# A change to a kernel

A Trainium2 kernel in raw Bass for eight cores. Each change is traced through the code before it is run; then its result is given, and at the end why.

## The inputs

From the reference program:

~~~python
kernel_name = 'mk_seq_postln_d1_jaxref_2048_784d1f'
def setup_inputs(seed: int = 0):
    np.random.seed(seed)
    _w = jnp.asarray
    def _L0_attn_setup():
        import jax, jax.numpy as jnp
        import numpy as np
        NUM_HEADS = 16
        HEAD_DIM = 128
        key = jax.random.key(seed)
        x = jax.random.normal(key, (2, 2048, 2048), dtype=jnp.float32)
        return {'x': x}
    _L0_attn_in = _L0_attn_setup()
    def _L0_ffn_setup():
        import jax, jax.numpy as jnp
        import numpy as np
        from jax import lax
        H = 2048
        I = 1408
        E = 16
        TOP_K = 6
        IS = 2 * I
        def _swiglu(x, w13_, w2_):
            gu = x @ w13_.T
            g, u = jnp.split(gu, 2, axis=-1)
            return jax.nn.silu(g) * u @ w2_.T
        key = jax.random.key(seed)
        ks = jax.random.split(key, 6)
        return {'hidden_states': jax.random.normal(ks[0], (1, 2048, H), jnp.float32), 'gate_w': jax.random.normal(ks[1], (E, H), jnp.float32) * 0.02, 'w13': jax.random.normal(ks[2], (E, 2 * I, H), jnp.float32) * 0.02, 'w2': jax.random.normal(ks[3], (E, H, I), jnp.float32) * 0.02, 'sw13': jax.random.normal(ks[4], (2 * IS, H), jnp.float32) * 0.02, 'sw2': jax.random.normal(ks[5], (H, IS), jnp.float32) * 0.02}
    _L0_ffn_in = _L0_ffn_setup()
    _d = {
        "L0_attn_x": _L0_attn_in["x"],
        "L0_ffn_gate_w": _L0_ffn_in["gate_w"],
        "L0_ffn_w13": _L0_ffn_in["w13"],
        "L0_ffn_w2": _L0_ffn_in["w2"],
        "L0_ffn_sw13": _L0_ffn_in["sw13"],
        "L0_ffn_sw2": _L0_ffn_in["sw2"],
    }
    _x0 = _d["L0_attn_x"]
    _d["L0_attn_x"] = jax.random.normal(jax.random.fold_in(jax.random.key(seed), 1), (4, 2048, 2048), dtype=_x0.dtype)
    del _x0
    return _d
~~~

## The kernel

This version passes the check below. Parts that the changes do not touch are left out, as marked.

~~~python
import numpy as np
import ml_dtypes
import concourse.bass as bass
import concourse.mybir as mybir
from concourse import bacc
from concourse.bass_utils import run_bass_kernel_spmd
F32 = mybir.dt.float32
BF16 = mybir.dt.bfloat16
I32 = mybir.dt.int32
I16 = mybir.dt.int16
U32 = mybir.dt.uint32
U8 = mybir.dt.uint8
AF = mybir.ActivationFunctionType
ALU = mybir.AluOpType
AX = mybir.AxisListType
B = 4
L = 2048
H = 2048
NH = 16
NT = 8
NE = 16
IC = 11
SCALE = 1.0 / float(np.sqrt(128.0))
CBIG = 1.0e30
CAP = 1024
TORD = [0, 4, 1, 5, 2, 6, 3, 7]
N_LIST = [16, 14, 12, 10, 8, 6, 4, 2]
SEQ = [0, 7, 1, 6, 2, 5, 3, 4]
STEPS = 8 * NH
LAG = 6
VW = 130
JORD = [x for i in range(11) for x in (i, 11 + i)]
SJORD = [x for i in range(22) for x in (i, 22 + i)]
def build_program(nc):
    d_xmy = nc.dram_tensor("xmy", [1024, H], F32, kind="ExternalInput").ap()
    d_xv = nc.dram_tensor("xv", [NH, 128, L], F32, kind="ExternalInput").ap()
    d_xk = nc.dram_tensor("xk", [NH, 128, L], F32, kind="ExternalInput").ap()
    d_w13 = nc.dram_tensor("w13t", [NE, 11, 128, 4096], F32, kind="ExternalInput").ap()
    d_sw13 = nc.dram_tensor("sw13t", [22, 128, 4096], F32, kind="ExternalInput").ap()
    d_w2 = nc.dram_tensor("w2t", [NE, 4, 128, IC * 512], F32, kind="ExternalInput").ap()
    d_sw2 = nc.dram_tensor("sw2t", [8, 128, IC * 512], F32, kind="ExternalInput").ap()
    d_gw = nc.dram_tensor("gwt", [16, 128, 16], F32, kind="ExternalInput").ap()
    d_id = nc.dram_tensor("identb", [128, 128], BF16, kind="ExternalInput").ap()
    d_mask = nc.dram_tensor("maskb", [128, 256], BF16, kind="ExternalInput").ap()
    d_one = nc.dram_tensor("onesb", [128, 128], BF16, kind="ExternalInput").ap()
    d_lts = nc.dram_tensor("ltsm", [128, 128], BF16, kind="ExternalInput").ap()
    d_gcon = nc.dram_tensor("gcon", [128, 48], F32, kind="ExternalInput").ap()
    d_tokid = nc.dram_tensor("tokid", [128, 8], I32, kind="ExternalInput").ap()
    d_out = nc.dram_tensor("out", [1024, H], F32, kind="ExternalOutput").ap()
    d_x1 = nc.dram_tensor("x1rows", [1024, H], BF16, kind="Internal").ap()
    d_list = nc.dram_tensor("toklist", [128 * 128, 1], I32, kind="Internal").ap()
    d_ybase = nc.dram_tensor("ybase", [128, NE * 32], F32, kind="ExternalInput").ap()
    d_y = nc.dram_tensor("yrows", [2 * CAP, H], BF16, kind="Internal").ap()
    d_yaddr = nc.dram_tensor("yaddr", [1, NE * 32], I32, kind="Internal").ap()
    y_bytes = d_y.bitcast(U8).rearrange("r c -> (r c)")
    from contextlib import ExitStack
    with ExitStack() as ctx:
        def sb(name, cols, dt):
            return ctx.enter_context(nc.sbuf_tensor(name, [128, cols], dt))
        def sem(name):
            return ctx.enter_context(nc.semaphore(name))
        stream = sb("stream", NT * H, F32)
        xt = sb("xt", NT * H, BF16)
        arena = sb("arena", 25600, BF16)
        wbufs = [sb(f"wb{i}", 4096, BF16) for i in range(4)]
        wsbufs = [sb(f"ws{i}", IC * 512, BF16) for i in range(2)]
        idb = sb("idb", 128, BF16)
        oneb = sb("oneb", 128, BF16)
        ltsb = sb("ltsb", 128, BF16)
        maskb = sb("maskb_sb", 256, BF16)
        sgs = [sb("sg0", 512, F32), sb("sg1", 512, F32)]
        comb = sb("comb", NT * 16, F32)
        cidx = sb("cidx", NT * 16, I32)
        tlist = sb("tlist", 128, I32)
        ridx = sb("ridx", NT * 6, I32)
        nreg = sb("nreg", NE * 10, I16)
        gcon = sb("gconb", 48, F32)
        tokid = sb("tokidb", 8, I32)
        stv = sb("stat", 96, F32)
        ps_big = ctx.enter_context(nc.psum_tensor("pb_big", [128, 2048], F32))
        ps_small = ctx.enter_context(nc.psum_tensor("pb_small", [128, 1024], F32))
        pbth = [ctx.enter_context(nc.psum_tensor(f"pbt{i}", [128, 1024], BF16)) for i in "AB"]
        pbs = [ps_big[:, 512 * i:512 * i + 512] for i in range(4)]
        pbs += [ps_small[:, 512 * i:512 * i + 512] for i in range(2)]
        pb4, pb5 = pbs[4], pbs[5]
        s_xin = [sem(f"s_xin{i}") for i in range(NT)]
        s_const = sem("s_const")
        s_constc = sem("s_constc")
# ... lines 89 to 101 left out
        s_pvev = sem("s_pvev")
        s_xt = sem("s_xt")
        s_sq = sem("s_sq")
        s_var = sem("s_var")
        s_std = sem("s_std")
        s_ln = sem("s_ln")
# ... lines 108 to 119 left out
        s_xr = [sem(f"s_xr{i}") for i in range(4)]
        s_tr = [sem("s_tr0"), sem("s_tr1")]
        s_trev = [sem("s_trev0"), sem("s_trev1")]
        s_m1g = sem("s_m1g")
        s_m1u = sem("s_m1u")
        s_silu = sem("s_silu")
        s_mul = sem("s_mul")
        s_m2 = sem("s_m2")
        s_m2ev = [sem("s_m2ev0"), sem("s_m2ev1")]
        s_y = [sem(f"s_y{i}") for i in range(8)]
        s_cb = [sem(f"s_cb{i}") for i in range(3)]
        s_cbz = sem("s_cbz")
        s_addr = sem("s_addr")
        s_yz = sem("s_yz")
        s_zero = sem("s_zero")
        s_addrd = sem("s_addrd")
        s_comb = sem("s_comb")
        def ar(off, n):
            return arena[:, off:off + n]
        VB = [xt[:, 2080 * i:2080 * i + 16 * VW] for i in range(3)]
        KTB = [ar(15360 + 2048 * i, 2048) for i in range(2)]
        KIN = [wbufs[i][:].bitcast(F32) for i in range(2)]
        VIN = [wbufs[2 + i][:].bitcast(F32) for i in range(2)]
        IDT, ONE = idb[:], oneb[:]
        def units(i):
            ncols = N_LIST[SEQ[i % 8]] * 128
            return [(0, 1024), (1024, ncols)] if i % 2 == 0 else [(0, ncols)]
        def unit_no(i, u):
            return 3 * (i // 2) + (u if i % 2 == 0 else 2)
        def s_psum(i):
            return ps_big if i % 2 == 0 else ps_small
        def p_buf(i):
            r = i // 2 % 3
            return xt[:, 6240 + 2048 * r:8288 + 2048 * r] if i % 2 == 0 else xt[:, 12384 + 1024 * r:13408 + 1024 * r]
        def pt_buf(i):
            r = i // 2 % 5
            return ar(2048 * r, 2048) if i % 2 == 0 else ar(10240 + 1024 * r, 1024)
        def pt_use(i):
            return 16 * (i // 10 + 1)
        def o_psum(i):
            return pbth[i % 2][:].bitcast(F32)
        def junk(n):
            return ar(16384, H) if n == 0 else ar(0, H)
        XR0, CB0, H0 = 0, 8192, 14336
        GWS = ar(H0 + 11008, 256)
        def scratch(off, cols):
            return ar(H0 + 4096 + 2 * off, 2 * cols).bitcast(F32)
        def st_tile(tt):
            return stream[:, tt * H:(tt + 1) * H]
        def x1r(tt):
            return ar(tt * H, H) if tt < 7 else wsbufs[1][:, 0:H]
        def xrow(t):
            return ar(XR0 + (t % 4) * H, H)
        def yslot(i):
            return ar(CB0 + i * 512, 512)
        def cbuf(t):
            return ar(CB0 + (t % 3) * H, H)
        def hcol(k, half):
            return ar(H0 + k * 1024 + half * 512, 512)
        def m1_no(e, k):
            return 22 + e * 11 + k
        def m2_bank(n):
            return pbs[n % 6][:, 0:512]
        def turn_after(g, i):
            return 3 * g + i if i < 3 and 3 * g + i < 8 else None
        def m2_no(e, g, i):
            return 64 + e * 32 + g * 8 + i
        def xr_use(e, t):
            return 2 * e + t // 4 + 1
        def cb_use(e, t):
            return (8 * e + t) // 3 + 1
        def cslot(e, t):
            return (8 * e + t) % 3
        with nc.Block() as block:
            @block.sync
            def _(E):
                def load_k(h):
                    if h >= 2:
                        E.wait_ge(s_kcast, h - 1)
                    E.dma_start(out=KIN[h % 2], in_=d_xk[h]).then_inc(s_kin[h % 2], 16)
                def load_v(h):
                    if h >= 2:
                        E.wait_ge(s_vcast, h - 1)
                    E.dma_start(out=VIN[h % 2], in_=d_xv[h]).then_inc(s_vin[h % 2], 16)
# ... lines 204 to 207 left out
                for i in range(STEPS):
# ... lines 209 to 218 left out
                    if h == 0:
                        tt = SEQ[idx]
                        E.dma_start(out=st_tile(tt), in_=d_xmy[tt * 128:(tt + 1) * 128, :]).then_inc(s_xin[tt], 16)
                E.wait_ge(s_fill, 1)
                E.dma_start(out=d_list.rearrange("(p c) o -> p (c o)", p=128), in_=tlist[:]
# ... lines 224 to 231 left out
                E.wait_ge(s_addr, 1)
                E.dma_start(out=d_yaddr, in_=scratch(1280, 512)[0:1, :].bitcast(I32)).then_inc(s_addrd, 16)
                E.wait_ge(s_zero, 1)
                for a in range(2 * CAP // 128):
                    E.dma_start(out=d_y[a * 128:(a + 1) * 128, :], in_=xrow(3)).then_inc(s_yz, 16)
                E.wait_ge(s_ids, 16 * 48)
                E.dma_start(out=tlist[:], in_=d_list.rearrange("(p c) o -> p (c o)", p=128)
                            ).then_inc(s_list, 16)
                E.wait_ge(s_addrd, 16)
                for e in range(NE):
                    if e > 1:
                        E.wait_ge(s_comb, 8 * (e - 1))
                    for g in range(4):
                        n0 = e * 32 + g * 8
                        regs = [E.alloc_register(f"yaddr{n0 + i}") for i in range(8)]
                        E.load(regs, d_yaddr[0:1, n0:n0 + 8])
                        at = [E.snap(r, donate=True) for r in regs]
                        for i in range(8):
                            n = m2_no(e, g, i)
                            rows = y_bytes[bass.ds(at[i], 128 * 2 * H)].rearrange("(p c) -> p c", p=128)
                            E.wait_ge(s_m2ev[n % 2], n // 2 + 1)
                            E.dma_start(out=rows[:, 0:1024], in_=yslot(i).bitcast(U8),
                                        bounds_check="skip_entire_dma").then_inc(s_y[i], 16)
                        for r in regs:
                            E.free_register(r)
                for idx, tt in enumerate(SEQ):
                    E.wait_ge(s_ln, NT + idx + 1)
                    E.dma_start(out=d_out[tt * 128:(tt + 1) * 128, :], in_=st_tile(tt)
                                ).then_inc(s_out, 16)
                E.wait_ge(s_out, 16 * NT)
            @block.gpsimd
            def _(E):
                def cast_k(h):
                    E.wait_ge(s_kin[h % 2], 16 * (h // 2 + 1))
                    if h >= 2:
                        E.wait_ge(s_qk, 12 * (h - 1))
                    E.tensor_copy(KTB[h % 2], KIN[h % 2]).then_inc(s_kcast, 1)
                def cast_v(h):
                    E.wait_ge(s_vin[h % 2], 16 * (h // 2 + 1))
                    if h >= 3:
                        E.wait_ge(s_pv, 8 * (h - 2))
                    E.tensor_copy(VB[h % 3].rearrange("p (kt d) -> p kt d", d=VW)[:, :, 0:128],
                                  VIN[h % 2].rearrange("p (kt d) -> p kt d", d=128)).then_inc(s_vcast, 1)
                def load_w13(j):
                    if j >= 22 + NE * 11:
                        return
                    if j >= 4:
                        E.wait_ge(s_m1u, j - 3)
                    src = d_sw13[j] if j < 22 else d_w13[(j - 22) // 11, (j - 22) % 11]
                    E.dma_start(out=wbufs[j % 4][:], in_=src).then_inc(s_w13[j % 4], 16)
                def load_w2(wj):
                    if wj >= 8 + NE * 4:
                        return
                    if wj >= 2:
                        E.wait_ge(s_m2, 8 * (wj - 1))
                    src = d_sw2[wj] if wj < 8 else d_w2[(wj - 8) // 4, (wj - 8) % 4]
                    E.dma_start(out=wsbufs[wj % 2][:], in_=src).then_inc(s_w2[wj % 2], 16)
                def fetch_rows(e, t):
                    if e >= NE:
                        return
                    if t >= 4:
                        E.wait_ge(s_tr[1], 8 * e + t - 3)
                    elif e > 0:
                        E.wait_ge(s_tr[1], 8 * e + t - 3)
                    E.indirect_dma_start(
                        out=xrow(t), out_offset=None, in_=d_x1,
                        in_offset=bass.IndirectOffsetOnAxis(
                            ap=tlist[:, e * 8 + t:e * 8 + t + 1].bitcast(U32), axis=0),
                        bounds_check=last_row, oob_is_err=False).then_inc(s_xr[t % 4], 16)
                def fetch_y(e, t):
                    if e < 0:
                        return
                    if t == 0:
                        for i in range(8):
                            E.wait_ge(s_y[i], 16 * 4 * (e + 1))
                    if 8 * e + t >= 3:
                        E.wait_ge(s_comb, 8 * e + t - 2)
                    E.indirect_dma_start(
                        out=ar(CB0 + cslot(e, t) * H, H), out_offset=None, in_=d_y,
                        in_offset=bass.IndirectOffsetOnAxis(
                            ap=cidx[:, t * 16 + e:t * 16 + e + 1].bitcast(U32), axis=0),
                        bounds_check=last_y, oob_is_err=False).then_inc(s_cb[cslot(e, t)], 16)
                last_row, last_y, last_id = (E.alloc_register(n) for n in ("last_row", "last_y", "last_id"))
                E.reg_mov(last_row, 1023)
                E.reg_mov(last_y, 2 * CAP - 1)
                E.reg_mov(last_id, 128 * 128 - 1)
                for h in range(NH):
                    cast_k(h)
                    cast_v(h)
                    if h == 1:
                        E.dma_start(out=GWS.rearrange("p (a b) -> p a b", b=16),
                                    in_=d_gw.rearrange("a p b -> p a b")).then_inc(s_gw, 16)
                E.wait_ge(s_kcast, NH)
                E.wait_ge(s_vcast, NH)
                E.wait_ge(s_pv, STEPS)
                for j in range(2):
                    load_w13(j)
                E.wait_ge(s_xt, 16 * NT)
                for j in range(2, 4):
                    load_w13(j)
                load_w2(0)
                for j in range(11):
                    load_w13(j + 4)
                    if j == 5:
                        E.wait_ge(s_x1, 16 * NT)
                        load_w2(1)
                    if j == 2:
                        E.wait_ge(s_idx, 1)
                        E.wait_ge(s_filled, 16)
                    if j >= 3:
                        for n in range(6 * (j - 3), 6 * (j - 2)):
                            tt, r = divmod(n, 6)
                            E.indirect_dma_start(
                                out=d_list, out_offset=bass.IndirectOffsetOnAxis(
                                    ap=ridx[:, n:n + 1].bitcast(U32), axis=0),
                                in_=tokid[:, tt:tt + 1], in_offset=None,
                                bounds_check=last_id, oob_is_err=False).then_inc(s_ids, 16)
                for wj in range(4):
                    load_w2(wj + 2)
                for j in range(11, 22):
                    load_w13(j + 4)
                    if j == 13:
                        E.wait_ge(s_list, 16)
                        E.wait_ge(s_x1, 16 * NT)
                        E.wait_ge(s_yz, 16 * (2 * CAP // 128))
                        for t in range(4):
                            fetch_rows(0, t)
# ... lines 359 to 363 left out
                E.wait_ge(s_cbz, 1)
                for e in range(NE):
                    for k in range(11):
                        load_w13(m1_no(e, k) + 4)
                        if k == 1:
                            for t in range(3):
                                fetch_y(e - 1, t)
                        elif 4 <= k <= 8:
                            fetch_y(e - 1, k - 1)
                        if k in (2, 3, 9, 10):
                            fetch_rows(e + 1, {2: 0, 3: 1, 9: 2, 10: 3}[k])
                    for g in range(4):
                        if g < 2:
                            for t in ((4, 5, 6), (7,))[g]:
                                fetch_rows(e + 1, t)
                        load_w2(8 + e * 4 + g + 2)
                for t in range(8):
                    fetch_y(NE - 1, t)
            @block.tensor
            def _(E):
                def scores(i):
                    h, idx = divmod(i, 8)
                    ncols = N_LIST[SEQ[idx]] * 128
                    for u, (lo, hi) in enumerate(units(i)):
                        n = unit_no(i, u)
                        if n >= 3:
                            E.wait_ge(s_exp, n - 2)
                        last = hi == ncols
                        for c in range(lo, hi, 512):
                            w = min(512, hi - c)
                            ins = E.matmul(s_psum(i)[:, c:c + w], KTB[h % 2][:, ncols - 128:ncols],
                                           KTB[h % 2][:, c:c + w], start=True, stop=not (last and c + w == hi))
                        if last:
                            ins = E.matmul(s_psum(i)[:, ncols - 256:ncols], IDT, maskb[:], start=False, stop=True)
                        ins.then_inc(s_qk, 1)
                def values(i):
                    h, idx = divmod(i, 8)
                    N = N_LIST[SEQ[idx]]
                    E.wait_ge(s_pt[i % 10], pt_use(i))
                    if i >= 2:
                        E.wait_ge(s_pvev, i - 1)
                    for kt in range(N):
                        ins = E.matmul(o_psum(i)[:, 0:129], pt_buf(i)[:, kt * 128:(kt + 1) * 128],
                                       VB[h % 3][:, kt * VW:kt * VW + 129],
                                       start=(kt == 0), stop=(kt == N - 1))
                    ins.then_inc(s_pv, 1)
# ... lines 410 to 423 left out
                E.wait_ge(s_gw, 16)
                E.wait_ge(s_xt, 16 * NT)
                for hc in range(16):
                    for tt in range(NT):
# ... lines 428 to 433 left out
                def positions():
                    mask = ar(H0 + 10752, 128)
                    E.wait_ge(s_msk, 1)
                    E.matmul(pb5[:, 0:128], ltsb[:], mask, start=True, stop=False, skip_group_check=True)
                    for t in range(NT):
                        for t2 in range(t + 1, NT):
                            E.matmul(pb5[:, t2 * 16:(t2 + 1) * 16], ONE, mask[:, t * 16:(t + 1) * 16],
                                     start=False, stop=False, skip_group_check=True)
                    for t in range(NT):
                        ins = E.matmul(pb5[:, 128:144], ONE, mask[:, t * 16:(t + 1) * 16],
                                       start=False, stop=(t == NT - 1), skip_group_check=True)
                    ins.then_inc(s_pos, 1)
# ... lines 446 to 474 left out
                def turn_rows(e, t):
                    if e >= NE:
                        return
                    E.wait_ge(s_xr[t % 4], 16 * xr_use(e, t))
                    for b in range(2):
                        if 8 * e + t > 0:
                            E.wait_ge(s_trev[b], 8 * e + t)
                        for q in range(8):
                            hc = 8 * b + q
                            ins = E.transpose(pbth[b][:, q * 128:(q + 1) * 128],
                                              xrow(t)[:, hc * 128:(hc + 1) * 128], IDT)
                        ins.then_inc(s_tr[b], 1)
                def shared_m2(ihalf):
                    E.wait_ge(s_mul, 11 * (ihalf + 1))
                    if ihalf == 0:
                        E.wait_ge(s_idx, 1)
                    for wj in range(4 * ihalf, 4 * ihalf + 4):
                        E.wait_ge(s_w2[wj % 2], 16 * (wj // 2 + 1))
                        for tt in range(NT):
                            m2(wj * 8 + tt, wj, tt, None)
                            if wj >= 4 and turn_after(wj - 4, tt) is not None:
                                turn_rows(0, turn_after(wj - 4, tt))
                    for b in range(2):
                        E.wait_ge(s_m2ev[b], 16 * (ihalf + 1))
# ... lines 499 to 531 left out
            def _(E):
# ... lines 533 to 536 left out
                def peak(i):
                    for u, (lo, hi) in enumerate(units(i)):
                        E.wait_ge(s_qk, unit_no(i, u) + 1)
                        c = i % 8 + 16 * u
                        E.reduce_max(stv[:, c:c + 1], s_psum(i)[:, lo:hi], axis=AX.X, negate=True)
                def shift(i):
                    dst, first = stv[:, 8 + i % 8:9 + i % 8], stv[:, i % 8:i % 8 + 1]
                    if i % 2 == 0:
                        ins = E.tensor_scalar(dst, first, stv[:, 16 + i % 8:17 + i % 8], SCALE,
                                              op0=ALU.min, op1=ALU.mult)
                    else:
                        ins = E.tensor_scalar(dst, first, SCALE, None, op0=ALU.mult)
                    ins.then_inc(s_max, 1)
                def total(j):
                    E.wait_ge(s_pv, j + 1)
                    E.reciprocal(stv[:, 24 + j % 8:25 + j % 8], o_psum(j)[:, 128:129])
                def add_out(j):
                    h, idx = divmod(j, 8)
                    s = SEQ[idx]
                    if h == 0:
                        E.wait_ge(s_xin[s], 16)
                    dst = stream[:, s * H + h * 128: s * H + (h + 1) * 128]
                    E.scalar_tensor_tensor(out=dst, in0=o_psum(j)[:, 0:128], scalar=stv[:, 24 + j % 8:25 + j % 8],
                                           in1=dst, op0=ALU.mult, op1=ALU.add).then_inc(s_pvev, 1)
                def ln_sum(idx):
                    E.reduce_sum(stv[:, 32 + idx:33 + idx], st_tile(SEQ[idx]), axis=AX.X)
                def ln_stats(n, g):
                    c = 4 * g
                    E.wait_ge(s_sq, NT * n + 4 * (g + 1))
                    E.drain()
                    mean, var, t = stv[:, 48 + c:52 + c], stv[:, 56 + c:60 + c], stv[:, 64 + c:68 + c]
                    rstd, nb = stv[:, 72 + c:76 + c], stv[:, 80 + c:84 + c]
                    E.tensor_scalar(mean, stv[:, 32 + c:36 + c], 1.0 / H, None, op0=ALU.mult)
                    E.tensor_scalar(var, stv[:, 40 + c:44 + c], 1.0 / H, None, op0=ALU.mult)
                    E.drain()
                    E.tensor_mul(t, mean, mean)
                    E.drain()
                    E.tensor_sub(var, var, t)
                    E.drain()
                    E.tensor_scalar(var, var, 1e-5, None, op0=ALU.add)
                    E.drain().then_inc(s_var, 1)
                    E.wait_ge(s_std, 2 * n + g + 1)
                    E.reciprocal(rstd, stv[:, 88 + c:92 + c])
                    E.drain()
                    E.tensor_mul(t, rstd, rstd)
                    E.drain()
                    E.tensor_mul(t, t, var)
                    E.drain()
                    E.tensor_scalar(t, t, -0.5, 1.5, op0=ALU.mult, op1=ALU.add)
                    E.drain()
                    E.tensor_mul(rstd, rstd, t)
                    E.drain()
                    E.scalar_tensor_tensor(out=nb, in0=mean, scalar=-1.0, in1=rstd, op0=ALU.mult, op1=ALU.mult)
                    E.drain()
                for i in range(STEPS + LAG + 1):
                    j = i - LAG - 1
                    if i < STEPS:
                        peak(i)
                    if j >= 0:
                        total(j)
                    E.drain()
                    if i < STEPS:
                        shift(i)
                    if j >= 0:
                        add_out(j)
                    if STEPS - 8 <= j < STEPS - 4:
                        E.drain()
                        ln_sum(j - STEPS + 8)
                for g in range(2):
                    if g == 1:
# ... lines 607 to 609 left out
                    for idx in range(4 * g, 4 * g + 4):
                        tt = SEQ[idx]
                        E.tensor_scalar(x1r(tt), st_tile(tt), stv[:, 48 + idx:49 + idx], stv[:, 72 + idx:73 + idx],
                                        op0=ALU.subtract, op1=ALU.mult).then_inc(s_cast, 1)
                def te(ap):
                    return ap.rearrange("p (t e) -> p t e", e=16)
                def over_e(ap):
                    return ap.unsqueeze(2).to_broadcast([128, 8, 16])
                def over_t(ap):
                    return ap.unsqueeze(1).to_broadcast([128, 8, 16])
                lg, ex, mk, cc = (scratch(128 * i, 128) for i in range(4))
# ... lines 621 to 625 left out
                def choose():
                    E.wait_ge(s_gmm, 1)
                    E.reduce_max(ml, te(pb4[:, 0:128]), axis=AX.X)
                    E.drain()
                    E.tensor_tensor(te(lg), te(pb4[:, 0:128]), over_e(ml), op=ALU.subtract)
                    E.drain().then_inc(s_gmx, 1)
                    E.wait_ge(s_gexp, 1)
                    for tt in range(NT):
                        E.max(out=m8[:, tt * 8:(tt + 1) * 8], in_=ex[:, tt * 16:(tt + 1) * 16])
                    E.drain()
                    for tt in range(NT):
                        E.max_index(out=i8[:, tt * 8:(tt + 1) * 8], in_max=m8[:, tt * 8:(tt + 1) * 8],
                                    in_values=ex[:, tt * 16:(tt + 1) * 16])
                    E.drain()
                    E.tensor_copy(i8f, i8)
                    E.drain()
                    E.tensor_tensor(
                        hot.rearrange("p (t r e) -> p t r e", t=8, r=6),
                        i8f.rearrange("p (t r) -> p t r", r=8)[:, :, 0:6].unsqueeze(3).to_broadcast([128, 8, 6, 16]),
                        gcon[:, 0:16].unsqueeze(1).unsqueeze(1).to_broadcast([128, 8, 6, 16]), op=ALU.is_equal)
                    E.drain()
                    E.reduce_sum(te(mk), hot.rearrange("p (t r e) -> p t e r", t=8, r=6), axis=AX.X)
                    E.drain()
                    E.tensor_copy(maskb, mk).then_inc(s_msk, 1)
                    E.tensor_mul(cc, ex, mk)
                    E.reduce_sum(den, te(ex), axis=AX.X)
                    E.drain()
                    E.reduce_sum(tsum, te(cc), axis=AX.X)
                    E.drain()
                    E.scalar_tensor_tensor(out=den, in0=den, scalar=1e-20, in1=tsum, op0=ALU.mult, op1=ALU.add)
                    E.drain()
                    E.reciprocal(den, den)
                    E.drain()
                    E.tensor_tensor(te(comb[:]), te(cc), over_e(den), op=ALU.mult)
# ... lines 660 to 662 left out
                def place():
# ... lines 664 to 672 left out
                    E.drain()
                    E.tensor_tensor(nb, pb5[:, 128:144], na, op=ALU.subtract)
                    E.tensor_scalar(nd, na, -1.0, 512.0, op0=ALU.mult, op1=ALU.add)
                    E.tensor_tensor(te(ge), te(pos), over_t(na), op=ALU.is_ge)
                    E.drain()
                    E.tensor_tensor(te(ge), te(ge), over_t(nd), op=ALU.mult)
                    E.drain()
                    E.tensor_add(cp, pos, ge)
                    E.drain()
                    E.tensor_copy(cpi, cp)
                    E.tensor_tensor(te(cp), te(cp), over_t(gcon[:, 16:32]), op=ALU.add)
                    E.tensor_scalar(ge, mk, -32768.0, 32768.0, op0=ALU.mult, op1=ALU.add)
                    E.drain()
                    E.tensor_add(cidx[:], cp, ge)
                    E.tensor_scalar(pos.bitcast(I32), cpi, 127, 7, op0=ALU.bitwise_and,
                                    op1=ALU.logical_shift_left)
                    E.drain()
                    E.tensor_scalar(cpi, cpi, 7, None, op0=ALU.logical_shift_right)
                    E.drain()
                    E.tensor_tensor(cp, pos.bitcast(I32), cpi, op=ALU.add)
                    E.drain()
                    E.tensor_tensor(te(cp), te(cp), over_t(gcon[:, 32:48]), op=ALU.add)
                    E.drain()
                    E.tensor_tensor(
                        prod.rearrange("p (t r e) -> p t r e", t=8, r=6),
                        hot.rearrange("p (t r e) -> p t r e", t=8, r=6),
                        te(cp).unsqueeze(2).to_broadcast([128, 8, 6, 16]), op=ALU.mult)
                    E.drain()
                    E.reduce_sum(pos[:, 0:48], prod.rearrange("p (a e) -> p a e", e=16), axis=AX.X)
                    E.drain()
                    E.tensor_copy(ridx[:], pos[:, 0:48])
# ... lines 704 to 719 left out
                def mul(j):
                    k = j if j < 11 else (j - 11) % 11
                    E.wait_ge(s_m1u, j + 1)
                    E.wait_ge(s_silu, j + 1)
                    for half in range(2):
                        ins = E.tensor_mul(hcol(k, half), sgs[half][:], pbs[2 + half][:, 0:512])
                    ins.then_inc(s_mul, 1)
                def shared_ev(wj):
                    q, hb = divmod(wj, 2)
                    for tt in range(NT):
                        n = wj * 8 + tt
                        c0 = tt * H + (q % 2) * 1024 + hb * 512
                        dst = stream[:, c0:c0 + 512]
                        E.wait_ge(s_m2, n + 1)
                        E.scalar_tensor_tensor(out=dst, in0=m2_bank(n), scalar=1.0, in1=dst,
                                               op0=ALU.mult, op1=ALU.add).then_inc(s_m2ev[n % 2], 1)
                        if wj >= 4 and turn_after(wj - 4, tt) is not None:
                            turned(0, turn_after(wj - 4, tt))
                def turned(e, t):
                    if e >= NE:
                        return
                    E.wait_ge(s_tr[0], 8 * e + t + 1)
                    E.tensor_copy(xt[:].rearrange("p (hc c) -> p hc c", hc=16)[:, 0:8, t * 128:(t + 1) * 128],
                                  pbth[0][:].rearrange("p (a b) -> p a b", a=8)).then_inc(s_trev[0], 1)
                def combine(e, t):
                    if e < 0:
                        return
                    E.wait_ge(s_cb[cslot(e, t)], 16 * cb_use(e, t))
                    E.scalar_tensor_tensor(out=st_tile(t), in0=ar(CB0 + cslot(e, t) * H, H),
                                           scalar=comb[:, t * 16 + e:t * 16 + e + 1], in1=st_tile(t),
                                           op0=ALU.mult, op1=ALU.add).then_inc(s_comb, 1)
                E.wait_ge(s_ln, NT)
                choose()
                mul(0)
                place()
                for j in range(1, 11):
                    if j == 6:
                        E.wait_ge(s_addrd, 16)
                        E.wait_ge(s_x1, 16 * NT)
                        E.memset(xrow(3), 0.0).then_inc(s_zero, 1)
                    mul(j)
                for wj in range(4):
                    shared_ev(wj)
                E.wait_ge(s_x1, 16 * NT)
                E.memset(ar(CB0, 3 * H), 0.0).then_inc(s_cbz, 1)
                for j in range(11, 22):
                    mul(j)
                for wj in range(4, 8):
                    shared_ev(wj)
                E.drain()
                for e in range(NE):
                    for k in range(11):
                        mul(m1_no(e, k))
                        if 3 <= k:
                            combine(e - 1, k - 3)
                    if e > 0:
                        E.wait_ge(s_comb, 8 * e)
                    for g in range(4):
                        for i in range(8):
                            n = m2_no(e, g, i)
                            if n % 2 == 0:
                                E.wait_ge(s_m2, n + 1)
                                if e * 4 + g > 0:
                                    E.wait_ge(s_y[i], 16 * (e * 4 + g))
                                E.tensor_copy(yslot(i), m2_bank(n)).then_inc(s_m2ev[0], 1)
                            if turn_after(g, i) is not None:
                                turned(e + 1, turn_after(g, i))
                for t in range(8):
                    combine(NE - 1, t)
                E.drain()
                for idx in range(8):
                    ln_sum(idx)
                for g in range(2):
                    ln_stats(1, g)
                    for idx in range(4 * g, 4 * g + 4):
                        tt = SEQ[idx]
                        E.tensor_scalar(st_tile(tt), st_tile(tt), stv[:, 48 + idx:49 + idx], stv[:, 72 + idx:73 + idx],
                                        op0=ALU.subtract, op1=ALU.mult).then_inc(s_ln, 1)
            @block.scalar
            def _(E):
                for dst, src in ((IDT, d_id), (maskb[:], d_mask)):
                    E.dma_start(out=dst, in_=src).then_inc(s_const, 16)
                for dst, src in ((ONE, d_one), (ltsb[:], d_lts), (gcon[:], d_gcon), (tokid[:], d_tokid),
                                 (scratch(2440, 512), d_ybase)):
                    E.dma_start(out=dst, in_=src).then_inc(s_constc, 16)
                for i in range(STEPS):
                    E.wait_ge(s_max, i + 1)
                    if i >= 6:
                        E.wait_ge(s_pt[(i - 6) % 10], pt_use(i - 6))
                    for lo, hi in units(i):
                        E.activation(p_buf(i)[:, lo:hi], s_psum(i)[:, lo:hi], AF.Exp,
                                     bias=stv[:, 8 + i % 8:9 + i % 8], scale=SCALE).then_inc(s_exp, 1)
                def ln_squares(n, g):
                    for idx in range(4 * g, 4 * g + 4):
                        tt = SEQ[idx]
                        if n == 0:
                            E.wait_ge(s_pvev, 8 * (NH - 1) + idx + 1)
                        else:
                            E.wait_ge(s_comb, 8 * (NE - 1) + tt + 1)
                        if idx > 0:
                            E.wait_ge(s_sq, NT * n + idx)
                        E.activation(junk(n), st_tile(tt), AF.Square, accum_out=stv[:, 40 + idx:41 + idx]
                                     ).then_inc(s_sq, 1)
                def ln_std(n, g):
                    E.wait_ge(s_var, 2 * n + g + 1)
                    E.activation(stv[:, 88 + 4 * g:92 + 4 * g], stv[:, 56 + 4 * g:60 + 4 * g], AF.Sqrt
                                 ).then_inc(s_std, 1)
                ln_squares(0, 0)
                ln_std(0, 0)
                ln_squares(0, 1)
                ln_std(0, 1)
                for idx, tt in enumerate(SEQ):
                    E.wait_ge(s_cast, idx + 1)
                    E.activation(st_tile(tt), st_tile(tt), AF.Identity, bias=stv[:, 80 + idx:81 + idx],
                                 scale=stv[:, 72 + idx:73 + idx]).then_inc(s_ln, 1)
                E.wait_ge(s_gmx, 1)
                E.activation(scratch(128, 128), scratch(0, 128), AF.Exp).then_inc(s_gexp, 1)
                def silu(j):
                    E.wait_ge(s_m1g, j + 1)
                    if j > 0:
                        E.wait_ge(s_mul, j)
                    for half in range(2):
                        ins = E.activation(sgs[half][:], pbs[half][:, 0:512], AF.Silu)
                    ins.then_inc(s_silu, 1)
                def turned(e, t):
                    if e >= NE:
                        return
                    E.wait_ge(s_tr[1], 8 * e + t + 1)
                    E.activation(xt[:].rearrange("p (hc c) -> p hc c", hc=16)[:, 8:16, t * 128:(t + 1) * 128],
                                 pbth[1][:].rearrange("p (a b) -> p a b", a=8), AF.Copy).then_inc(s_trev[1], 1)
                for j in range(22):
                    silu(j)
                for t in range(8):
                    turned(0, t)
                for e in range(NE):
                    for k in range(11):
                        silu(m1_no(e, k))
                    E.wait_ge(s_cbz, 1)
                    if e > 0:
                        E.wait_ge(s_comb, 8 * e)
                    for g in range(4):
                        for i in range(8):
                            n = m2_no(e, g, i)
                            if n % 2 == 1:
                                E.wait_ge(s_m2, n + 1)
                                if e * 4 + g > 0:
                                    E.wait_ge(s_y[i], 16 * (e * 4 + g))
                                E.activation(yslot(i), m2_bank(n), AF.Copy).then_inc(s_m2ev[1], 1)
                            if turn_after(g, i) is not None:
                                turned(e + 1, turn_after(g, i))
                ln_squares(1, 0)
                ln_std(1, 0)
                ln_squares(1, 1)
                ln_std(1, 1)
    return nc
def _host_prep(L0_ffn_gate_w, L0_ffn_w13, L0_ffn_w2, L0_ffn_sw13, L0_ffn_sw2):
    gw = np.asarray(L0_ffn_gate_w, dtype=np.float32)
    w13 = np.asarray(L0_ffn_w13, dtype=np.float32)
    w2 = np.asarray(L0_ffn_w2, dtype=np.float32)
    sw13 = np.asarray(L0_ffn_sw13, dtype=np.float32)
    sw2 = np.asarray(L0_ffn_sw2, dtype=np.float32)
    w13t = w13.reshape(16, 22, 128, 16, 128).transpose(0, 1, 4, 3, 2).reshape(16, 22, 128, 2048)
    w13t = np.ascontiguousarray(
        w13t[:, JORD].reshape(16, 11, 2, 128, 2048).transpose(0, 1, 3, 2, 4).reshape(16, 11, 128, 4096))
    sw13t = sw13.reshape(44, 128, 16, 128).transpose(0, 3, 2, 1).reshape(44, 128, 2048)
    sw13t = np.ascontiguousarray(
        sw13t[SJORD].reshape(22, 2, 128, 2048).transpose(0, 2, 1, 3).reshape(22, 128, 4096))
    w2t = np.ascontiguousarray(
        w2.transpose(0, 2, 1).reshape(16, 11, 128, 4, 512).transpose(0, 3, 2, 1, 4).reshape(16, 4, 128, 5632))
    sw2t = np.ascontiguousarray(
        sw2.T.reshape(2, 11, 128, 4, 512).transpose(0, 3, 2, 1, 4).reshape(8, 128, 5632))
    gwt = np.ascontiguousarray(gw.T.reshape(16, 128, 16))
    identb = np.eye(128, dtype=ml_dtypes.bfloat16)
    dd = np.arange(128)[:, None]
    kl = np.arange(128)[None, :]
    onesb = np.ones((128, 128), dtype=ml_dtypes.bfloat16)
    masks = np.zeros((2, 128, 256), dtype=np.float32)
    masks[1, :, 0:128] = -CBIG
    masks[:, :, 128:256] = -CBIG * (kl > dd)
    masks = masks.astype(ml_dtypes.bfloat16)
    lts = (dd < kl).astype(ml_dtypes.bfloat16)
    ee = np.arange(16, dtype=np.float32)
    gcon = np.broadcast_to(np.concatenate([ee, ee % 2 * CAP, ee * 8])[None, :], (128, 48)).copy()
    tokid = np.ascontiguousarray(np.arange(1024, dtype=np.int32).reshape(8, 128).T)
    e, g, i = np.meshgrid(np.arange(16), np.arange(4), np.arange(8), indexing="ij")
    yb = (e % 2 * CAP + np.array(TORD)[i] * 128) * (2 * H) + g * 1024
    ybase = np.broadcast_to(yb.reshape(1, -1).astype(np.float32), (128, 512)).copy()
    return (w13t, sw13t, w2t, sw2t, gwt, identb, onesb, masks,
            lts, gcon, tokid, ybase)
def _row_tiles(role):
    return [(N_LIST[s] - 1 - role) for s in range(8)]
# ... lines 911 to 949 left out
~~~

## The check

Each version is built for the chip and then run in the instruction-level simulator with its race detector on. The run must end, and the outputs must be finite and agree with the reference within bounds. A version can fail by a data race, a semaphore race, a deadlock, NaN or inf, wrong values, a read of memory that it has not written, or a refusal by the build. The simulator fills memory that was never written with NaN and refuses most reads of bytes that still belong to an earlier tile.

## Change 1, to the kernel above

~~~diff
--- before.py
+++ after.py
@@ -129,6 +129,10 @@
         s_y = [sem(f"s_y{i}") for i in range(8)]
         s_cb = [sem(f"s_cb{i}") for i in range(3)]
         s_cbz = sem("s_cbz")
+        s_tail = [sem(f"s_tail{i}") for i in range(8)]
+        s_half = [sem(f"s_half{i}") for i in range(2)]
+        s_nb = sem("s_nb")
+        s_lnb = sem("s_lnb")
         s_addr = sem("s_addr")
         s_yz = sem("s_yz")
         s_zero = sem("s_zero")
@@ -159,7 +163,7 @@
         def o_psum(i):
             return pbth[i % 2][:].bitcast(F32)
         def junk(n):
-            return ar(16384, H) if n == 0 else ar(0, H)
+            return ar(16384, H) if n == 0 else sgs[0][:].bitcast(BF16)
         XR0, CB0, H0 = 0, 8192, 14336
         GWS = ar(H0 + 11008, 256)
         def scratch(off, cols):
@@ -188,6 +192,9 @@
             return 2 * e + t // 4 + 1
         def cb_use(e, t):
             return (8 * e + t) // 3 + 1
+        cidx2 = maskb[:, 0:32].bitcast(I32)
+        def tail_slot(half, t):
+            return ar(XR0 + t * 1024, 1024) if half == 0 else ar(H0 + t * 1024, 1024)
         def cslot(e, t):
             return (8 * e + t) % 3
         with nc.Block() as block:
@@ -255,7 +262,10 @@
                         for r in regs:
                             E.free_register(r)
                 for idx, tt in enumerate(SEQ):
-                    E.wait_ge(s_ln, NT + idx + 1)
+                    if idx < 6:
+                        E.wait_ge(s_ln, NT + idx + 1)
+                    else:
+                        E.wait_ge(s_lnb, idx - 5)
                     E.dma_start(out=d_out[tt * 128:(tt + 1) * 128, :], in_=st_tile(tt)
                                 ).then_inc(s_out, 16)
                 E.wait_ge(s_out, 16 * NT)
@@ -377,8 +387,20 @@
                             for t in ((4, 5, 6), (7,))[g]:
                                 fetch_rows(e + 1, t)
                         load_w2(8 + e * 4 + g + 2)
-                for t in range(8):
-                    fetch_y(NE - 1, t)
+                last_y2 = E.alloc_register("last_y2")
+                E.reg_mov(last_y2, 4 * CAP - 1)
+                E.wait_ge(s_tr[1], 8 * NE)
+                for half in range(2):
+                    if half == 1:
+                        E.wait_ge(s_half[0], 8)
+                    for i in range(8):
+                        E.wait_ge(s_y[i], 16 * (4 * (NE - 1) + 2 + 2 * half))
+                    for t in SEQ:
+                        E.indirect_dma_start(
+                            out=tail_slot(half, t), out_offset=None, in_=d_y.rearrange("r (h c) -> (r h) c", h=2),
+                            in_offset=bass.IndirectOffsetOnAxis(
+                                ap=cidx2[:, half * 8 + t:half * 8 + t + 1].bitcast(U32), axis=0),
+                            bounds_check=last_y2, oob_is_err=False).then_inc(s_tail[t], 16)
             @block.tensor
             def _(E):
                 def scores(i):
@@ -562,8 +584,12 @@
                     E.reduce_sum(stv[:, 32 + idx:33 + idx], st_tile(SEQ[idx]), axis=AX.X)
                 def ln_stats(n, g):
                     c = 4 * g
-                    E.wait_ge(s_sq, NT * n + 4 * (g + 1))
-                    E.drain()
+                    E.wait_ge(s_sq, NT * (n + n) + 4 * (g + 1))
+                    E.drain()
+                    if n == 1:
+                        for a, b in ((32 + c, c), (40 + c, 8 + c)):
+                            E.tensor_add(stv[:, a:a + 4], stv[:, a:a + 4], stv[:, b:b + 4])
+                        E.drain()
                     mean, var, t = stv[:, 48 + c:52 + c], stv[:, 56 + c:60 + c], stv[:, 64 + c:68 + c]
                     rstd, nb = stv[:, 72 + c:76 + c], stv[:, 80 + c:84 + c]
                     E.tensor_scalar(mean, stv[:, 32 + c:36 + c], 1.0 / H, None, op0=ALU.mult)
@@ -587,7 +613,7 @@
                     E.tensor_mul(rstd, rstd, t)
                     E.drain()
                     E.scalar_tensor_tensor(out=nb, in0=mean, scalar=-1.0, in1=rstd, op0=ALU.mult, op1=ALU.mult)
-                    E.drain()
+                    E.drain().then_inc(s_nb, 1)
                 for i in range(STEPS + LAG + 1):
                     j = i - LAG - 1
                     if i < STEPS:
@@ -684,6 +710,10 @@
                     E.tensor_scalar(ge, mk, -32768.0, 32768.0, op0=ALU.mult, op1=ALU.add)
                     E.drain()
                     E.tensor_add(cidx[:], cp, ge)
+                    E.drain()
+                    for half in range(2):
+                        E.tensor_scalar(cidx2[:, half * 8:half * 8 + 8], te(cidx[:])[:, :, NE - 1], 2, half,
+                                        op0=ALU.mult, op1=ALU.add)
                     E.tensor_scalar(pos.bitcast(I32), cpi, 127, 7, op0=ALU.bitwise_and,
                                     op1=ALU.logical_shift_left)
                     E.drain()
@@ -748,6 +778,14 @@
                     E.scalar_tensor_tensor(out=st_tile(t), in0=ar(CB0 + cslot(e, t) * H, H),
                                            scalar=comb[:, t * 16 + e:t * 16 + e + 1], in1=st_tile(t),
                                            op0=ALU.mult, op1=ALU.add).then_inc(s_comb, 1)
+                def add_half(half, idx):
+                    t = SEQ[idx]
+                    dst = st_tile(t)[:, half * 1024:half * 1024 + 1024]
+                    E.wait_ge(s_tail[t], 16 * (half + 1))
+                    E.scalar_tensor_tensor(out=dst, in0=tail_slot(half, t),
+                                           scalar=comb[:, t * 16 + NE - 1:t * 16 + NE], in1=dst, op0=ALU.mult,
+                                           op1=ALU.add, accum_out=stv[:, 32 * half + idx:32 * half + idx + 1]
+                                           ).then_inc(s_half[half], 1)
                 E.wait_ge(s_ln, NT)
                 choose()
                 mul(0)
@@ -784,17 +822,22 @@
                                 E.tensor_copy(yslot(i), m2_bank(n)).then_inc(s_m2ev[0], 1)
                             if turn_after(g, i) is not None:
                                 turned(e + 1, turn_after(g, i))
-                for t in range(8):
-                    combine(NE - 1, t)
-                E.drain()
-                for idx in range(8):
-                    ln_sum(idx)
-                for g in range(2):
-                    ln_stats(1, g)
-                    for idx in range(4 * g, 4 * g + 4):
-                        tt = SEQ[idx]
-                        E.tensor_scalar(st_tile(tt), st_tile(tt), stv[:, 48 + idx:49 + idx], stv[:, 72 + idx:73 + idx],
-                                        op0=ALU.subtract, op1=ALU.mult).then_inc(s_ln, 1)
+                            if e == NE - 1 and g == 3:
+                                add_half(0, i)
+                def normal(idx):
+                    tt = SEQ[idx]
+                    E.tensor_scalar(st_tile(tt), st_tile(tt), stv[:, 48 + idx:49 + idx], stv[:, 72 + idx:73 + idx],
+                                    op0=ALU.subtract, op1=ALU.mult).then_inc(s_ln, 1)
+                for idx in range(5):
+                    add_half(1, idx)
+                ln_stats(1, 0)
+                for idx in range(5, 8):
+                    add_half(1, idx)
+                for idx in range(4):
+                    normal(idx)
+                ln_stats(1, 1)
+                for idx in range(4, 6):
+                    normal(idx)
             @block.scalar
             def _(E):
                 for dst, src in ((IDT, d_id), (maskb[:], d_mask)):
@@ -809,24 +852,27 @@
                     for lo, hi in units(i):
                         E.activation(p_buf(i)[:, lo:hi], s_psum(i)[:, lo:hi], AF.Exp,
                                      bias=stv[:, 8 + i % 8:9 + i % 8], scale=SCALE).then_inc(s_exp, 1)
-                def ln_squares(n, g):
+                def ln_squares(g):
                     for idx in range(4 * g, 4 * g + 4):
                         tt = SEQ[idx]
-                        if n == 0:
-                            E.wait_ge(s_pvev, 8 * (NH - 1) + idx + 1)
-                        else:
-                            E.wait_ge(s_comb, 8 * (NE - 1) + tt + 1)
+                        E.wait_ge(s_pvev, 8 * (NH - 1) + idx + 1)
                         if idx > 0:
-                            E.wait_ge(s_sq, NT * n + idx)
-                        E.activation(junk(n), st_tile(tt), AF.Square, accum_out=stv[:, 40 + idx:41 + idx]
+                            E.wait_ge(s_sq, idx)
+                        E.activation(junk(0), st_tile(tt), AF.Square, accum_out=stv[:, 40 + idx:41 + idx]
                                      ).then_inc(s_sq, 1)
+                def half_squares(half, idx):
+                    E.wait_ge(s_half[half], idx + 1)
+                    E.wait_ge(s_sq, NT * (1 + half) + idx)
+                    c = 8 + 32 * half + idx
+                    E.activation(junk(1), st_tile(SEQ[idx])[:, half * 1024:half * 1024 + 1024], AF.Square,
+                                 accum_out=stv[:, c:c + 1]).then_inc(s_sq, 1)
                 def ln_std(n, g):
                     E.wait_ge(s_var, 2 * n + g + 1)
                     E.activation(stv[:, 88 + 4 * g:92 + 4 * g], stv[:, 56 + 4 * g:60 + 4 * g], AF.Sqrt
                                  ).then_inc(s_std, 1)
-                ln_squares(0, 0)
+                ln_squares(0)
                 ln_std(0, 0)
-                ln_squares(0, 1)
+                ln_squares(1)
                 ln_std(0, 1)
                 for idx, tt in enumerate(SEQ):
                     E.wait_ge(s_cast, idx + 1)
@@ -867,10 +913,17 @@
                                 E.activation(yslot(i), m2_bank(n), AF.Copy).then_inc(s_m2ev[1], 1)
                             if turn_after(g, i) is not None:
                                 turned(e + 1, turn_after(g, i))
-                ln_squares(1, 0)
-                ln_std(1, 0)
-                ln_squares(1, 1)
-                ln_std(1, 1)
+                for idx in range(8):
+                    half_squares(0, idx)
+                for g in range(2):
+                    for idx in range(4 * g, 4 * g + 4):
+                        half_squares(1, idx)
+                    ln_std(1, g)
+                E.wait_ge(s_nb, 4)
+                for idx in range(6, 8):
+                    tt = SEQ[idx]
+                    E.activation(st_tile(tt), st_tile(tt), AF.Identity, bias=stv[:, 80 + idx:81 + idx],
+                                 scale=stv[:, 72 + idx:73 + idx]).then_inc(s_lnb, 1)
     return nc
 def _host_prep(L0_ffn_gate_w, L0_ffn_w13, L0_ffn_w2, L0_ffn_sw13, L0_ffn_sw2):
     gw = np.asarray(L0_ffn_gate_w, dtype=np.float32)
~~~

### Trace

1. The diff, hunk by hunk.
 - Twelve new semaphores: `s_tail[0..7]`, `s_half[0..1]`, `s_nb`, `s_lnb`.
 - `junk(1)` moves from `ar(0, H)` to `sgs[0]` viewed as bf16.
 - `cidx2` is laid over the SBUF tensor `maskb`; `tail_slot` is laid over arena 0..8192 (half 0) and 14336..22528 (half 1).
 - Sync: output tiles idx 6 and 7 wait on `s_lnb`.
 - GpSimd: `fetch_y(15, t)` becomes two sets of eight half-row gathers.
 - Vector `ln_stats`: new `s_sq` targets, adds of half sums, `s_nb` on the last drain.
 - `place` writes `cidx2`; `add_half` replaces `combine(15, t)` and `ln_sum`; `normal` covers six tiles.
 - Scalar: `half_squares`, and normalisation of two tiles.

2. Widths and space. `sgs[0]` is 512 fp32, so its bf16 view has 1024 columns, which matches the 1024-column square. `maskb[:, 0:32]` as int32 gives 16 columns, indices 0..15 for `half * 8 + t`. No SBUF tensor is added.

3. Does writing `cidx2` harm the causal mask? `maskb[:]` is read only by the last matmul of `scores`. `place` runs after `E.wait_ge(s_ln, NT)`, which follows all 128 `s_pvev`, hence all scores. Inside the vector block `E.tensor_copy(maskb, mk)` writes an unindexed name while `positions` reads `ar(H0 + 10752, 128)`; the name's binding is in left-out lines. `cidx2` is bound in the outer scope to the SBUF tensor, and the copy precedes its write anyway.

4. Index values. `E.drain()` stands between the `cidx` write and its read. Expert 15 has base 1024, so a chosen row is 1024..2047 and `2*idx + half` is at most 4095, equal to `last_y2`. An unchosen row is above 65536 and is skipped. All values lie far below 2^24, exact in fp32. `d_y` as `(r h) c` is contiguous: row 2r holds columns 0..1023 of r, which m2 groups g=0,1 write (1024 bytes each), and row 2r+1 holds g=2,3.

5. Are skipped rows finite? Half 0 keeps former `xrow` contents: arena 0..8192 was filled by `x1r(0..3)`, the zero memset and later gathers. Half 1 keeps `hcol(0..7, *)`, which `mul` fills for every expert. Both are finite bf16, and `comb` is zero for an unchosen expert because `cc = ex*mk`. The product is 0.

6. Is `tail_slot(0, t)` free? It ends at 8192, exactly where `yslot` and the combine buffers begin. GpSimd waits `s_tr[1] >= 128`; each of 16 experts gives eight turns, and the final ones run during expert 14. Every transpose that reads `xrow` is finished. `tail_slot(1, t)` overlays `hcol`. Its gathers wait `s_half[0] >= 8` and every `s_y[i] >= 16*64`; the last store follows the last eviction and so the last m2. Closed.

7. The `s_y` counts. Half 0 waits `16*(60+2)=992`, half 1 `16*64=1024`. Before group 62 refills `yslot(i)`, its evictor waits `16*62`, so only one store per `s_y[i]` is in flight and 992 means 62 whole stores.

8. Does the half-0 gather collide with stores of g=2,3 still running? The old code let no read of `d_y` overlap a store, since evictions waited `s_comb >= 8*e`. Now they can overlap in time. Bytes per row: the gather reads 0..2047 and the stores write 2048..4095. They share no byte. A detector that took the gather as the whole tensor would object; the 48 scatters into `d_list`, issued without waits between them, suggest actual addresses are used. By bytes there is no race.

9. Can vector block for ever in `add_half(0, 0)`, placed after the g=3, i=0 eviction? It needs `s_tail[0] >= 16`, so all stores of g=0,1. Those evictions come earlier on vector and scalar. GpSimd reaches the tail after `load_w2(71)`, which waits `s_m2 >= 560`, the end of g=1. The w2 piece for g=3 is therefore issued before the gathers, and none of this needs a later vector instruction. At i=7, `s_half[0]` reaches 8 and releases half 1. No cycle.

10. `s_tail[t]` receives 16 per half. Half 1 is issued only after all eight half-0 adds have passed their waits, so the value 16 cannot mix two gathers. The gather order `for t in SEQ` equals the add order.

11. Squares. After the first norm `s_sq` is 8. `half_squares(0, idx)` waits 8+idx and the second half 16+idx, which orders the junk writes. `ln_stats(1, g)` waits 20 and 24; `ln_stats(0, g)` still waits 4 and 8. Sums lie at columns 0..7 and 32..39, squares at 8..15 and 40..47; the added pairs (32+c, c) and (40+c, 8+c) agree, with drains on both sides. The last vector read of `sgs[0]` precedes `s_half[0]`, so the new junk is safe.

12. Tail order. Vector: adds 0..4 of half 1, `ln_stats(1,0)`, adds 5..7, `normal(0..3)`, `ln_stats(1,1)`, `normal(4,5)`. Scalar: squares 0..3, `ln_std(1,0)` at `s_var >= 3`, squares 4..7, `ln_std(1,1)` at 4. The adds for squares 0..3 come before `ln_stats(1,0)`; square 4 is fed too, and 5..7 come after `s_std` 3. Nothing blocks. `normal(0..3)` follows `s_sq >= 20`, so those tiles have been squared; 4 and 5 follow 24.

13. Scalar's last two tiles. `s_nb` gets one per `ln_stats`, four in all; `s_nb >= 4` follows the drain after `nb`, and all adds. `s_ln` ends at 8+6=14, the wait for idx 5. Idx 6 and 7 wait `s_lnb` 1 and 2.

14. `accum_out` on `scalar_tensor_tensor`: is the stored sum that of the output? The Trainium skill says the accumulator form is a main instruction and an accumulator read; it does not spell out this operation's reduction. With `op1=ALU.add` and an fp32 target, a sum is the natural reading. All operands are in SBUF and start at partition 0, so no quadrant conflict arises.

15. Removed waits: nothing now waits for `s_comb` above 120, which `combine(14, 7)` reaches.

16. Weighing: no certain fault appears. The riskiest new access is the half-0 gather beside the g=2,3 stores, closed by `16 * (4 * (NE - 1) + 2 + 2 * half)` and the column split. What remains open is the detector's granularity and the accumulator's meaning. The forecast is a pass.

Verdict before the run: it passes the check (chance of passing: 79 in 100).

### Result

The version passed the check. It also gave the right result on a Trainium2 chip.

## Why change 1 passed

A near version was refused by the build:

~~~text
AssertionError: ran out of SBUF while allocating tensor stat (dt.float32[128, 96]); need 384B, have 320B (base=229024, top=229344)
  line 968, in kernel: build_program(nc)
  line 80, in build_program: stv = sb("stat", 96, F32)
  line 59, in sb: return ctx.enter_context(nc.sbuf_tensor(name, [128, cols], dt))
~~~

From that version to this one:

~~~diff
--- before.py
+++ after.py
@@ -70,5 +70,4 @@
         maskb = sb("maskb_sb", 256, BF16)
         sgs = [sb("sg0", 512, F32), sb("sg1", 512, F32)]
-        cidx2 = sb("cidx2", 16, I32)
         comb = sb("comb", NT * 16, F32)
         cidx = sb("cidx", NT * 16, I32)
@@ -194,4 +193,5 @@
         def cb_use(e, t):
             return (8 * e + t) // 3 + 1
+        cidx2 = maskb[:, 0:32].bitcast(I32)
         def tail_slot(half, t):
             return ar(XR0 + t * 1024, 1024) if half == 0 else ar(H0 + t * 1024, 1024)
@@ -392,4 +392,6 @@
                 E.wait_ge(s_tr[1], 8 * NE)
                 for half in range(2):
+                    if half == 1:
+                        E.wait_ge(s_half[0], 8)
                     for i in range(8):
                         E.wait_ge(s_y[i], 16 * (4 * (NE - 1) + 2 + 2 * half))
~~~

The message pins the SBUF limit. The near version gave `cidx2` its own tensor, `sb("cidx2", 16, I32)`: 16 × 4 = 64 bytes per partition. Allocating `stat` then needed 384 bytes with 320 left, short by exactly 64. The passing version views `maskb[:, 0:32].bitcast(I32)` instead: the base falls from 229024 to 228960, and 228960 + 384 = 229344, the stated top, with nothing to spare. The rule, no allocation past the top, comes from the message.

The reuse is sound by the code. The mask's last reader is the final matmul of `scores`; `place` writes `cidx2` after `E.wait_ge(s_ln, NT)`, which follows all the attention outputs.

The other differing line is `E.wait_ge(s_half[0], 8)`. Both halves increment `s_tail[t]` by 16. Without it the half-1 gathers wait only for `s_y`, which shows, through the eviction of i=6 on the vector engine, that half-0 adds 0 to 5 have passed `E.wait_ge(s_tail[t], 16 * (half + 1))`, but does not show it for adds 6 and 7. For those two tiles increments from two gathers could then make up 16; the Trainium skill's DMA page warns of two in-flight DMAs sharing a semaphore. The near version never got that far, so this effect is not run. With the line, all eight adds precede the second gathers.

The trace in hindsight. The forecast was right. Steps 3 and 10 cover the lines that differ: the mask is dead when `place` writes `cidx2`, and `s_half[0]` at 8 separates the two uses of `s_tail[t]`. Step 2 says no SBUF tensor is added, which is the point the near version failed on; it did not show that the space is full to the byte.

Step 3 left the vector block's `maskb` binding to unprinted lines but did not depend on it. Step 8 inferred the detector's granularity and step 14 guessed the accumulator's meaning. The simulator's pass settles the first for this check; the right results in the simulator and on the chip support the second.

To carry over. When a late phase needs a small extra table and SBUF is nearly full, check that it lies over a buffer whose last reader is ordered before the new write. When two rounds of DMAs share a completion semaphore and a wait takes the first round's count alone, check that this wait has passed, or that the first round's increments have been waited for, before the second is issued.
